# A change to a kernel

A Trainium2 kernel in raw Bass. Each change is traced through the code before it is run; then its result is given, and at the end why.

## The inputs

From the reference program:

~~~python
kernel_name = 'mk_decoder_postln_d2_seqx_r4_a55b09'
~~~

The reference program's inputs, by name, type and shape:

~~~text
x: float32 [4, 1024, 256]
ctx_1024: float32 [4, 77, 256]
L0_attn_rel_pos: float32 [1]
L0_attn_Wq: float32 [256, 256]
L0_attn_Wk: float32 [256, 256]
L0_attn_Wv: float32 [256, 256]
L0_attn_Wo: float32 [256, 256]
L0_xattn_W_out: float32 [256, 256]
L0_xattn_b_out: float32 [256]
L0_ffn_router_w: float32 [256, 64]
L0_ffn_router_b: float32 [64]
L0_ffn_w1: float32 [64, 256, 64]
L0_ffn_b1: float32 [64, 64]
L0_ffn_w2: float32 [64, 64, 256]
L0_ffn_b2: float32 [64, 256]
L0_ffn_sw1: float32 [2, 256, 512]
L0_ffn_sb1: float32 [2, 512]
L0_ffn_sw2: float32 [2, 512, 256]
L0_ffn_sb2: float32 [2, 256]
L1_attn_w_q: float32 [64, 256]
L1_attn_w_k: float32 [64, 256]
L1_attn_w_v: float32 [64, 256]
L1_attn_w_o: float32 [256, 64]
L1_attn_gate: float32 [1]
L1_attn_memory: float32 [64, 64]
L1_attn_memory_norm: float32 [64]
L1_xattn_W_q: float32 [256, 256]
L1_xattn_W_k: float32 [256, 256]
L1_xattn_W_v: float32 [256, 256]
L1_xattn_W_o: float32 [256, 256]
L1_xattn_b_o: float32 [256]
L1_ffn_router_w: float32 [8, 256]
L1_ffn_w_gate: float32 [8, 512, 256]
L1_ffn_w_up: float32 [8, 512, 256]
L1_ffn_w_down: float32 [8, 256, 512]
~~~

## The kernel

This version passes the check below. Parts that the changes do not touch are left out, as marked.

~~~python
from contextlib import ExitStack
import numpy as np
import concourse.bass as bass
from concourse import mybir
F32 = mybir.dt.float32
ALU = mybir.AluOpType
ACT = mybir.ActivationFunctionType
AX = mybir.AxisListType
P = 128
NB, SEQ, DM = 4, 1024, 256
NT = NB * SEQ
KC = DM // P
# ... lines 13 to 16 left out
RH, RD = 8, 32
MEM = 64
STEPS = SEQ // P
LN_EPS = 1e-5
CLIP = 1e-6
E0, H0, HS, ES = 64, 64, 512, 2
E1, H1, K1 = 8, 512, 2
CAP = NT + P
K0 = 8
R0 = 2 * P
PAIRS0 = (NT * K0 // R0 + E0) // 2
ROWS0 = 2 * PAIRS0 * R0
ROWS1 = NT * K1 // P + E1
ROW = DM + 4
# ... lines 31 to 40 left out
def take(nc, sems, name):
    sems.append(nc.alloc_semaphore(name))
    return sems[-1]
# ... lines 44 to 47 left out
        self.eng, self.sem, self.n = eng, sem, 0
# ... lines 49 to 55 left out
    order = []
    for n in range(STEPS + max(ahead for _, ahead, _ in sequence)):
        for stage, ahead, part in sequence:
# ... lines 59 to 86 left out
def attention_phase(nc, sems, layer, d, src, src_t, dst, dst_t, experts, prefetch, lists, listed=None, spare=None,
                    slots=None, weights=None, page_ends=None):
    first = layer == 0
    order = steady(SEQUENCE0 if first else SEQUENCE1)
    prep_jobs = [] if first else [(("key", b, 0), "narrow") for b in range(NB)]
    plan = Banks(prep_jobs + bank_jobs(order), {"wide": ["w"], "narrow": [0, 1, 2, 3]})
    score_scale = 1.0 if first else float(XD) ** -0.5
    E = experts
    TS = NB * P
    with ExitStack() as ctx:
        def sb(name, shape, dt=F32):
            return ctx.enter_context(nc.sbuf_tensor(f"{name}_{layer}", shape, dt))
        def sem(name):
            return take(nc, sems, f"{name}_{layer}")
        wide = ctx.enter_context(nc.psum_tensor(f"wide_{layer}", [P, 4, 512], F32))
        psum = {k: ctx.enter_context(nc.psum_tensor(f"bank{k}_{layer}", [P, 512], F32)) for k in range(4)}
        psum["w"] = wide
        ident = sb("ident", [P, P])
# ... lines 105 to 115 left out
        half = sb("half", [P, NB])
        eps = sb("eps", [P, NB])
# ... lines 118 to 123 left out
        stats = sb("stats", [P, 2, NB, 6])
        mv = sb("mv", [P, 2, NB, 2])
# ... lines 126 to 139 left out
            xt = sb("xt", [P, 2, KC, TS])
# ... lines 141 to 156 left out
            before = sb("before", [P, P])
# ... lines 158 to 162 left out
            base = sb("base", [P, E])
# ... lines 164 to 179 left out
            xt = sb("xt", [P, KC, TS])
# ... lines 181 to 191 left out
            before = sb("before", [P, P])
            ones_sq = sb("ones_sq", [P, P])
            list_at = sb("list_at", [P, E])
            dest = sb("dest", [P, NB, K1])
# ... lines 196 to 207 left out
            unit = sb("unit", [P, 1])
# ... lines 209 to 220 left out
        consts = sem("consts")
        ready = sem("ready")
# ... lines 223 to 226 left out
        xt_in = [sem(f"xt_in{k}") for k in range(2)] if first else None
        mv_done = [sem("mv1_done"), sem("mv2_done")]
        rstd = [sem("rstd1"), sem("rstd2")]
# ... lines 230 to 238 left out
        scattered = [sem(f"scattered{k}") for k in range(3 if first else 1)]
# ... lines 240 to 259 left out
        def blanks(i):
            most = [(NB * P * K0 * (n + 1) // R0 + E - 1) // 8 + 1 for n in range(STEPS)]
            return range(most[i - 1] if i else 0, most[i])
# ... lines 263 to 266 left out
        loads = [(ident[:], d["ident"]), (head_mask[:], d["head_mask"]), (causal[:], d["causal"]),
                 (wout[:], col(d["wout"])), (bout[:], d["bout"]), (router[:], col(d["router"])),
                 (ctx_t, d["ctx_t"].rearrange("b (c p) n -> p b c n", p=P))]
# ... lines 270 to 288 left out
        block = ctx.enter_context(nc.Block())
        @block.sync
        def _(sp):
            def load(i):
                span = slice(i * P, (i + 1) * P)
                sp.dma_start(x[:, i % 2], src[:, span, :].rearrange("b s n -> s b n")).then_inc(x_in[i % 2], 16)
# ... lines 295 to 310 left out
            for n in range(STEPS + 3):
# ... lines 312 to 321 left out
                if 0 <= i < STEPS:
# ... lines 323 to 333 left out
                    else:
                        sp.wait_ge(x2_done, NB * (i + 1))
                        sp.dma_start(out_rows[span], rows[:, :, 0, 0:DM]).then_inc(sent_rows, 16)
# ... lines 337 to 344 left out
            sp.wait_ge(sent_rows, 16 * STEPS)
            if first:
                sp.wait_ge(sent_cols, 64 * STEPS)
        @block.gpsimd
        def _(pool):
            step = Step(pool, pool_step)
            def norm_scale(which, i):
                var, mean = mv[:, which, :, 1], mv[:, which, :, 0]
                pool.wait_ge(mv_done[which], 2 * (i + 1))
# ... lines 354 to 356 left out
                nc.gpsimd.tensor_tensor(rs[:, which, 3], rs[:, which, 2], rs[:, which, 1], ALU.mult)\
                    .then_inc(rstd[which], 1)
            nc.gpsimd.memset(half[:], -0.5)
            nc.gpsimd.memset(minus[:], -1.0)
            nc.gpsimd.memset(eps[:], LN_EPS).then_inc(pool_ready, 1)
# ... lines 362 to 364 left out
            if not first:
                nc.gpsimd.memset(unit[:], 1.0).then_inc(pool_ready, 1)
                nc.gpsimd.memset(rows[:], 0.0).then_inc(pool_ready, 1)
            pool.wait_ge(pool_ready, POOL_READY - (2 if first else 0))
            pool.wait_ge(consts, 16 * len(loads))
# ... lines 370 to 373 left out
            for stage, i, part_no in order:
                if stage == "ln1":
                    norm_scale(0, i)
                    pool.wait_ge(x1_done, NB * (i + 1))
                    if i >= ahead:
                        emptied(pool, ("wout", i - ahead, 1))
                    nc.gpsimd.tensor_tensor(x1b[:, i % ahead], x[:, i % 2], bout[:].unsqueeze(1).broadcast_to([P, NB, DM]), ALU.add)\
                        .then_inc(x1b_done, 1)
                if stage == "ln2":
                    norm_scale(1, i)
                    if not first:
                        pool.wait_ge(x2_done, NB * (i + 1))
# ... lines 386 to 392 stand in the diff
                        for k in range(0, 5) if part_no == 0 else range(5, K0):
                            pool.indirect_dma_start(
                                out=lists, out_offset=bass.IndirectOffsetOnAxis(ap=slots[:, b, i, k:k + 1], axis=0),
                                in_=z2[i % 3][:, b, :], in_offset=None).then_inc(scattered[i % 3], 16)
                if stage == "rank" and not first:
                    pool.wait_ge(slot_done, i + 1)
                    pool.wait_ge(copy_done, i + 1)
                    for b in range(NB):
                        for k in range(K1):
                            at = b * K1 + k
                            pool.indirect_dma_start(
                                out=lists, out_offset=bass.IndirectOffsetOnAxis(ap=slot_u[:, at:at + 1], axis=0),
                                in_=rows[:, b, k, :], in_offset=None).then_inc(scattered[0], 16)
            if not first:
# ... lines 407 to 413 stand in the diff
                empties(nc.scalar.activation(out, in_, ACT.Copy), job)
            if not first:
                act.wait_ge(consts, 16 * len(loads))
                nc.scalar.activation(small[:, 0:1], gate[:], ACT.Exp, scale=-1.0).then_inc(gate_exp, 1)
            for job in order:
                stage, i, p = job
                pair = slice(2 * p, 2 * p + 2)
                if stage in ("v", "kt"):
                    ps = filled(act, job)
                    move((v if stage == "v" else kr)[:, pair], ps[:].rearrange("p (b n) -> p b n", b=2), job)
                if stage == "mix":
                    ps = filled(act, job)
                    move(ot[:, :, p * 2 * P:(p + 1) * 2 * P], ps[:].rearrange("p (c n) -> p c n", c=KC), job)
# ... lines 427 to 758 left out
        def _(pe):
# ... lines 760 to 785 left out
            for job in order:
# ... lines 787 to 969 left out
                if stage == "pv":
                    emptied(pe, ("sc", i, p))
                    for what in range(2):
                        for c in range(KC):
                            at = (what * KC + c) * P
# ... lines 975 to 1006 left out
                if stage == "cwt":
                    pe.wait_ge(cw_done, i + 1)
                    for b in range(NB):
                        ins = tr(out[0:E, toks(b)], cw[:, b], ident[:])
                    fills(ins, job)
                if stage == "b2":
                    emptied(pe, ("cwt", i, 0))
                    for bb in range(2):
                        ins = mm(out[:, bb * DM:(bb + 1) * DM], cwt[:, toks(2 * p + bb)], b2[:], start=True, stop=True)
                    fills(ins, job)
# ... lines 1017 to 1025 stand in the diff
        def sem(name):
# ... lines 1027 to 1041 stand in the diff
        plan_i = sb("plan_i", [1, P, 2], I32)
        x = sb("x", [P, NX, 2, 2, DM])
        xt = sb("xt", [P, 2, 2, KC, R0])
        w1s = sb("w1s", [P, NW, 2, KC, H0])
# ... lines 1046 to 1053 stand in the diff
        x_full = [sem(f"x_full{h}") for h in range(2)]
        xt_done = [sem(f"xt_done{h}") for h in range(2)]
        staged = sem("staged")
        h_full, h_done = sem("h_full"), sem("h_done")
# ... lines 1058 to 1117 stand in the diff
            def work(ins):
# ... lines 1119 to 1125 stand in the diff
                for h in range(2):
                    lanes = slice(h * H0, (h + 1) * H0)
                    e = dve.value_load(plan_i[0:1, j, h:h + 1], min_val=0, max_val=E0 - 1)
                    nc.vector.tensor_copy(w1s[:, j % NW, h], w1[:, :, bass.ds(e * H0, H0)]).then_inc(staged, 1)
# ... lines 1130 to 1186 stand in the diff
                pe.wait_ge(h_done, j + 1)
                for t in range(2):
                    for h in range(2):
                        lanes = slice(h * H0, (h + 1) * H0)
                        if j and t == 0:
                            pe.wait_ge(y_done[h], j)
                        ins = mm(yp[h][:, t * DM:(t + 1) * DM], ht[lanes, j % 2, t * P:(t + 1) * P],
# ... lines 1194 to 1358 stand in the diff
    LOOP = (ROWS1 - 2) // 2
    with ExitStack() as ctx:
        def sb(name, shape, dt=F32):
            return ctx.enter_context(nc.sbuf_tensor(f"d_{name}", shape, dt))
        def sem(name):
            return take(nc, sems, f"d_{name}")
        def bank(name):
            return ctx.enter_context(nc.psum_tensor(f"d_{name}", [P, 512], F32))
        gp, up = [bank(f"gp{k}") for k in range(2)], [bank(f"up{k}") for k in range(2)]
        xp, hp, yp, tp = bank("xp"), bank("hp"), bank("yp"), bank("tp")
        wd = sb("wd", [P, E1 * HC, DM])
        ident = sb("ident", [P, P])
        ones_sq = sb("ones_sq", [P, P])
        list_at = sb("list_at", [P, E1])
        tile_no = sb("tile_no", [P, ROWS1])
# ... lines 1374 to 1380 left out
        passed = sb("passed", [P, 2, ROWS1, E1])
# ... lines 1382 to 1385 left out
        xt = sb("xt", [P, 2, KC, P])
        gate = sb("gate", [P, 2, H1])
        h = sb("h", [P, 2, H1])
        ht = sb("ht", [P, 2, HC, P])
        y = sb("y", [P, 2, DM])
        dest = sb("dest", [P, 2], U32)
        weight = sb("weight", [P, 2])
        gspot = sb("gspot", [P, 2, 2])
        ready = sem("ready")
        seen = sem("seen")
        consts = sem("consts")
        total = sem("total")
        plan = sem("plan")
        filled = sem("filled")
        x_in = [sem(f"x_in{k}") for k in range(2)]
        x_full, xt_done = sem("x_full"), sem("xt_done")
        taken = sem("taken")
        g_full, u_full = sem("g_full"), sem("u_full")
        g_done, h_done = sem("g_done"), sem("h_done")
        h_full, ht_done = sem("h_full"), sem("ht_done")
        y_full, y_done = sem("y_full"), sem("y_done")
        sent = [sem(f"sent{k}") for k in range(2)]
        loads = [(wd[:], d["wd"].rearrange("(c p) n -> p c n", p=P)), (ident[:], d["ident"]),
                 (ones_sq[:], d["ones_sq"]), (list_at[:], d["list_at"]), (tile_no[:], d["tile_no"]),
                 (padding[:], d["padding"])]
        PLANNED = 12
        block = ctx.enter_context(nc.Block())
# ... lines 1413 to 1425 left out
            def load(k, span):
                at = sp.value_load(row_i[0:1, span], min_val=0, max_val=E1 * CAP + E1 * P - P)
                sp.dma_start(x[:, k], lists[bass.ds(at, P), :]).then_inc(x_in[k], 16)
# ... lines 1429 to 1448 left out
        def scalar_tile(act, T, k, first=False, last=False):
# ... lines 1450 to 1460 left out
        def _(act):
            act.wait_ge(x_full, 1)
            nc.scalar.activation(xt[:, 0], xp[:, 0:DM].rearrange("p (c n) -> p c n", c=KC), ACT.Copy)\
                .then_inc(xt_done, 1)
            scalar_tile(act, 0, 0, first=True)
            with act.Fori(0, LOOP) as i:
                for k in (1, 0):
                    scalar_tile(act, 2 * i + 2 - k, k)
            scalar_tile(act, ROWS1 - 1, 1, last=True)
# ... lines 1470 to 1487 left out
            def work(ins):
                step[0] += 1
                ins.then_inc(plan, 1)
                dve.wait_ge(plan, step[0])
# ... lines 1492 to 1530 left out
            def rows_in(k, n):
                pe.wait_ge(x_in[k], 16 * n + 16)
                for c in range(KC):
                    ins = tr(xp[:, c * P:(c + 1) * P], x[:, k, c * P:(c + 1) * P], ident[:])
                ins.then_inc(x_full, 1)
            def inward(T, k, at, first=False):
                e = pe.value_load(expert_i[0:1, at], min_val=0, max_val=E1 - 1)
                pe.wait_ge(xt_done, T + 1)
                if not first:
                    pe.wait_ge(h_done, T - 1)
                for out, w, full in ((gp, wg, g_full), (up, wu, u_full)):
                    for c in range(KC):
                        ins = mm(out[k][:], xt[:, k, c], w[:, c, bass.ds(e * H1, H1)], start=c == 0, stop=c == KC - 1)
                    ins.then_inc(full, 1)
# ... lines 1545 to 1551 left out
            def outward(T, k, at):
                e = pe.value_load(expert_i[0:1, at], min_val=0, max_val=E1 - 1)
                pe.wait_ge(ht_done, T + 1)
                pe.wait_ge(y_done, T)
                for c in range(HC):
                    ins = mm(yp[:, 0:DM], ht[:, k, c], wd_flat[:, bass.ds(e * (HC * DM) + c * DM, DM)],
                             start=c == 0, stop=c == HC - 1)
                ins.then_inc(y_full, 1)
# ... lines 1560 to 1575 left out
def final_phase(nc, sems, src, results, out_rows):
    with ExitStack() as ctx:
        def sb(name, shape):
            return ctx.enter_context(nc.sbuf_tensor(f"f_{name}", shape, F32))
        def sem(name):
            return take(nc, sems, f"f_{name}")
        R = 4
        x = sb("x", [P, R, SUB, DM])
        y = sb("y", [P, R, K1, SUB, DM])
        stats = sb("stats", [P, SUB, 6])
        mv = sb("mv", [P, SUB, 4])
        half = sb("half", [P, 1])
        eps = sb("eps", [P, 1])
        loaded = [sem(f"loaded{k}") for k in range(R)]
        ready = sem("ready")
        chain = sem("chain")
        mv_done, ve_done, rstd = sem("mv_done"), sem("ve_done"), sem("rstd")
        out_done, sent = sem("out_done"), [sem(f"sent{k}") for k in range(R)]
        block = ctx.enter_context(nc.Block())
# ... lines 1595 to 1597 left out
        def _(sp):
            for T in range(TILES):
                k = T % R
                if T >= R:
                    sp.wait_ge(sent[k], 16 * (T // R))
                sp.dma_start(x[:, k], tiled(src[T * TOK:(T + 1) * TOK, :])).then_inc(loaded[k], 16)
                for c in range(K1):
                    at = c * NT + T * TOK
                    sp.dma_start(y[:, k, c], tiled(results[at:at + TOK, :])).then_inc(loaded[k], 16)
        @block.scalar
        def _(act):
            for T in range(TILES):
                act.wait_ge(out_done, T + 1)
                act.dma_start(tiled(out_rows[T * TOK:(T + 1) * TOK, :]), x[:, T % R]).then_inc(sent[T % R], 16)
            for k in range(R):
                act.wait_ge(sent[k], 16 * (TILES // R))
        @block.gpsimd
        def _(pool):
            nc.gpsimd.memset(half[:], -0.5)
            nc.gpsimd.memset(eps[:], LN_EPS).then_inc(ready, 1)
            pool.wait_ge(ready, 1)
            for T in range(TILES):
                pool.wait_ge(mv_done, T + 1)
                nc.gpsimd.tensor_tensor(mv[:, :, 2], mv[:, :, 1], eps[:].broadcast_to([P, SUB]), ALU.add)\
                    .then_inc(ve_done, 1)
                pool.wait_ge(ve_done, T + 1)
                nc.gpsimd.tensor_tensor(mv[:, :, 3], mv[:, :, 2], half[:].broadcast_to([P, SUB]), ALU.pow)\
                    .then_inc(rstd, 1)
        @block.vector
        def _(dve):
            n = 0
            for T in range(TILES):
# ... lines 1630 to 1642 left out
                ins.then_inc(mv_done, 1)
                dve.wait_ge(rstd, T + 1)
# ... lines 1645 to 1647 left out
                ins.then_inc(out_done, 1)
def decoder(nc, a, out):
    def scratch(name, shape):
        return nc.dram_tensor(name, shape, F32, kind="Internal").ap()
    res1, res1_t = scratch("res1", [NT, DM]), scratch("res1_t", [DM, NT])
    lists0, results0 = scratch("lists0", [ROWS0, DM]), scratch("results0", [ROWS0, DM])
    mid = scratch("mid", [NT, DM])
    res2 = scratch("res2", [NT, DM])
    lists = scratch("lists", [E1 * CAP + E1 * P, ROW])
    results = scratch("results", [K1 * NT + 2 * E1 * P, DM])
# ... lines 1658 to 1667 left out
    with ExitStack() as ctx:
        big = ctx.enter_context(nc.sbuf_tensor("big", [P, 4 * 4096], F32))
        sems = []
        def end_phase():
            nc.clear_and_free_semaphores(sems)
            nc.all_engine_barrier()
            sems.clear()
        w_in = ctx.enter_context(nc.semaphore("w_in"))
        listed = ctx.enter_context(nc.sbuf_tensor("listed", [P, E1], F32))
        page_ends0 = ctx.enter_context(nc.sbuf_tensor("page_ends0", [P, STEPS, E0], F32))
        slots0 = ctx.enter_context(nc.sbuf_tensor("slots0", [P, NB, STEPS, K0], mybir.dt.uint32))
        weights0 = ctx.enter_context(nc.sbuf_tensor("weights0", [P, NB, STEPS, K0], F32))
        halves = [big[:, n * 8192:(n + 1) * 8192] for n in range(2)]
        as_cols = [t.rearrange("p (c n) -> p c n", c=KC) for t in halves]
        def load_layer0(sp):
            sp.dma_start(as_cols[0], a["L0_w1"].rearrange("(c p) n -> p c n", p=P)).then_inc(w_in, 16)
        def load_layer1(sp):
            for t, name in zip(as_cols, ("L1_wg", "L1_wu")):
                sp.dma_start(t, a[name].rearrange("(c p) n -> p c n", p=P)).then_inc(w_in, 16)
# ... lines 1687 to 1697 stand in the diff
        end_phase()
        gated_phase(nc, sems, dict(wd=a["L1_wd"], **{k: a[k] for k in ("ident", "ones_sq", "list_at", "tile_no",
                                                                       "padding")}),
                    as_cols[0], as_cols[1], w_in, lists, listed[:], results)
        end_phase()
        final_phase(nc, sems, res2, results, out)
def shape_constants():
    gamma = 1.0 - 2.0 ** (-5.0 - np.arange(RH))
    at = np.arange(P)
    diff = at[None, :] - at[:, None]
# ... lines 1708 to 1722 left out
        "tile_no": np.broadcast_to(np.arange(ROWS1), (P, ROWS1)),
# ... lines 1724 to 1762 left out
~~~

## The check

Each version is built for the chip and then run in the instruction-level simulator with its race detector on. The run must end, and the outputs must be finite and agree with the reference within bounds. A version can fail by a data race, a semaphore race, a deadlock, NaN or inf, wrong values, a read of memory that it has not written, or a refusal by the build. The simulator fills memory that was never written with NaN and refuses most reads of bytes that still belong to an earlier tile.

## Change 1, to the kernel above

~~~diff
--- before.py
+++ after.py
@@ -386,7 +386,7 @@
                         nc.gpsimd.tensor_tensor(rows[:, :, 1, 0:DM], rows[:, :, 0, 0:DM],
                                                 unit[:].unsqueeze(1).broadcast_to([P, NB, DM]), ALU.mult)\
                             .then_inc(copy_done, 1)
-                if stage == "put":
+                if stage == "put" and i < STEPS - 1:
                     pool.wait_ge(slot_done, i + 1)
                     pool.wait_ge(blank[i], 16 * len(blanks(i)))
                     for b in range(NB):
@@ -407,7 +407,8 @@
                 pool.wait_ge(scattered[0], 16 * NB * K1 * STEPS)
             else:
                 for k in range(3):
-                    pool.wait_ge(scattered[k], 16 * NB * K0 * len(range(k, STEPS, 3)))
+                    pool.wait_ge(scattered[k], 16 * NB * K0 * len(range(k, STEPS - 1, 3)))
+                pool.wait_ge(blank[STEPS - 1], 16 * len(blanks(STEPS - 1)))
         @block.scalar
         def _(act):
             def move(out, in_, job):
@@ -1017,9 +1018,46 @@
 TOK = 512
 SUB = TOK // P
 TILES = NT // TOK
-def expert_phase(nc, sems, d, w1, w_in, lists, page_ends, results):
+UNITS = ES * HS // P
+TOTAL = STEPS * UNITS
+PAGES_OF_STEP = [(NB * P * K0 * (s + 1)) // R0 + E0 - 1 for s in range(STEPS)]
+def feed_order():
+    begun = (PAGES_OF_STEP[0] + 1) // 2
+    order, unit, eighth = [], [0], [0]
+    def units(n):
+        for _ in range(n):
+            if unit[0] <= TOTAL:
+                order.append(("unit", unit[0]))
+                if unit[0] and unit[0] % UNITS == 0:
+                    order.append(("base", unit[0] // UNITS - 1))
+                unit[0] += 1
+    def sums(n):
+        for _ in range(n):
+            if eighth[0] < STEPS * K0:
+                order.append(("sum", eighth[0]))
+                if eighth[0] >= K0 and eighth[0] % K0 == 4:
+                    order.append(("norm", eighth[0] // K0 - 1))
+                eighth[0] += 1
+    units(13)
+    for j in range(PAIRS0):
+        order.append(("pair", j))
+        if j < begun:
+            units(1 if j % 6 == 5 else 0)
+        else:
+            units((j - begun + 1) * 4 // 7 - (j - begun) * 4 // 7)
+        if j >= begun + 2:
+            sums(1)
+    while unit[0] <= TOTAL:
+        units(1)
+        sums(1)
+    sums(STEPS * K0)
+    order.append(("norm", STEPS - 1))
+    return order
+def feed_phase(nc, sems, d, w1, w_in, lists, page_ends, results, slots, weights, last_x2, last_slots, src, src_t, dst,
+               spare):
     I32 = mybir.dt.int32
-    PAIRS, NX, NW, NY = PAIRS0, 3, 3, 3
+    PAIRS, NX, NW, NY, NG, NA = PAIRS0, 3, 3, 2, 4, 3
+    order = feed_order()
     with ExitStack() as ctx:
         def sb(name, shape, dt=F32):
             return ctx.enter_context(nc.sbuf_tensor(f"e_{name}", shape, dt))
@@ -1027,15 +1065,18 @@
             return take(nc, sems, f"e_{name}")
         def bank(name):
             return ctx.enter_context(nc.psum_tensor(f"e_{name}", [P, 512], F32))
-        xp = [[bank(f"xp{h}{k}") for k in range(2)] for h in range(2)]
-        hp = [bank(f"hp{k}") for k in range(2)]
+        xp = [bank(f"xp{h}") for h in range(2)]
+        hp = bank("hp")
         yp = [bank(f"yp{h}") for h in range(2)]
+        sp_h = bank("sp_h")
+        sp_y = [bank(f"sp_y{k}") for k in range(2)]
+        picked = spare[:, 0:NG * NB * DM].rearrange("p (g b n) -> p g b n", g=NG, b=NB)
+        acc = [spare[:, n:n + NB * DM].rearrange("p (b n) -> p b n", b=NB) for n in (4096, 5120, 7168)]
         ident = sb("ident", [P, P])
         tile_no = sb("tile_no", [P, NB * K1])
         w2 = sb("w2", [P, E0, DM + 1])
         b1 = sb("b1", [P, 2, E0 // 2])
         number = sb("number", [P, 2])
-        passed = sb("passed", [P, 2, STEPS * E0])
         sums = sb("sums", [P, 2])
         of_page_i = sb("of_page_i", [P, 2, 2], I32)
         of_page = sb("of_page", [P, 2])
@@ -1046,8 +1087,19 @@
         w2s = sb("w2s", [P, NW, DM + 1])
         ht = sb("ht", [P, 2, R0])
         y = sb("y", [P, NY, 2, 2, DM])
-        consts = sem("consts")
+        passed = y[:].rearrange("p a b c n -> p (a b c n)")[:, 0:2 * STEPS * E0].rearrange("p (h n) -> p h n", h=2)
+        sw1 = sb("sw1", [P, KC, ES * HS])
+        sw2 = sb("sw2", [P, UNITS, DM])
+        sb1 = sb("sb1", [P, UNITS])
+        sx = sb("sx", [P, 2, KC, NB * P])
+        sh = sb("sh", [P, 2, NB * P])
+        half = sb("half", [P, NB])
+        eps = sb("eps", [P, NB])
+        stats = sb("stats", [P, NB, 6])
+        mv = sb("mv", [P, 2, NB, 4])
+        consts, consts2 = sem("consts"), sem("consts2")
         w2_in = sem("w2_in")
+        put = sem("put")
         plan = sem("plan")
         turned = sem("turned")
         x_in = [sem(f"x_in{n}") for n in range(NX)]
@@ -1058,60 +1110,151 @@
         y_full = sem("y_full")
         y_done = [sem(f"y_done{h}") for h in range(2)]
         sent = [sem(f"sent{n}") for n in range(NY)]
-        loads = [(ident[:], d["ident"]), (tile_no[:], d["tile_no"].rearrange("p b k -> p (b k)"))]
+        sx_in = [sem(f"sx_in{k}") for k in range(2)]
+        acc_first = [sem(f"acc_first{k}") for k in range(NA)]
+        acc_in = [sem(f"acc_in{k}") for k in range(NA)]
+        sh_full, sh_done = sem("sh_full"), sem("sh_done")
+        sy_full, sy_used = sem("sy_full"), sem("sy_used")
+        got = [sem(f"got{g}") for g in range(NG)]
+        summed = sem("summed")
+        stats_done, mv_done, ve_done, rstd = sem("stats_done"), sem("mv_done"), sem("ve_done"), sem("rstd")
+        out_done = sem("out_done")
+        stored = [sem(f"stored{k}") for k in range(NA)]
+        ready = sem("ready")
+        loads = [(sw1[:, :, e * HS:(e + 1) * HS], d["sw1"][e].rearrange("(c p) n -> p c n", p=P)) for e in range(ES)]
+        loads += [(sw2[:], d["sw2"].rearrange("e (c p) n -> p (e c) n", p=P)), (sb1[:], d["sb1"])]
+        loads2 = [(ident[:], d["ident"]), (tile_no[:], d["tile_no"].rearrange("p b k -> p (b k)"))]
         for h in range(2):
             for q in range(2):
-                loads.append((b1[h * H0:(h + 1) * H0, q], d["b1"][q * H0:(q + 1) * H0, :]))
+                loads2.append((b1[h * H0:(h + 1) * H0, q], d["b1"][q * H0:(q + 1) * H0, :]))
         PLANNED = 7
+        by_step = src.rearrange("(b s) n -> s b n", b=NB)
+        out_by_step = dst.rearrange("(b s) n -> s b n", b=NB)
         block = ctx.enter_context(nc.Block())
         def rows_of(dram, at):
             return dram[at * R0:(at + 1) * R0, :].rearrange("(p t) n -> p t n", t=2)
         @block.sync
         def _(sp):
-            for a, b in loads:
-                sp.dma_start(a, b).then_inc(consts, 16)
-            for h in range(2):
-                sp.dma_start(w2[h * H0:(h + 1) * H0, :, 0:DM], d["w2"].rearrange("(e p) n -> p e n", p=H0))\
-                    .then_inc(w2_in, 16)
-            for j in range(PAIRS):
+            def load_shared(s):
+                for b in range(NB):
+                    at = b * SEQ + s * P
+                    sp.dma_start(sx[:, s % 2, :, b * P:(b + 1) * P],
+                                 src_t[:, at:at + P].rearrange("(c p) n -> p c n", p=P)).then_inc(sx_in[s % 2], 16)
+            def load_pair(j):
                 if j >= NX:
                     for h in range(2):
                         sp.wait_ge(x_full[h], j - NX + 1)
                 for h in range(2):
                     sp.dma_start(x[:, j % NX, h], rows_of(lists, 2 * j + h)).then_inc(x_in[j % NX], 16)
+            def store_pair(j):
+                for h in range(2):
+                    sp.wait_ge(y_done[h], j + 1)
+                    sp.dma_start(rows_of(results, 2 * j + h), y[:, j % NY, h]).then_inc(sent[j % NY], 16)
+            load_shared(0)
+            for a, b in loads:
+                sp.dma_start(a, b).then_inc(consts, 16)
+            for a, b in loads2:
+                sp.dma_start(a, b).then_inc(consts2, 16)
+            for s in range(NA):
+                sp.dma_start(acc[s], by_step[s * P:(s + 1) * P]).then_inc(acc_first[s], 16)
+            load_shared(1)
+            for h in range(2):
+                sp.dma_start(w2[h * H0:(h + 1) * H0, :, 0:DM], d["w2"].rearrange("(e p) n -> p e n", p=H0))\
+                    .then_inc(w2_in, 16)
+            shared = 2
+            sp.wait_ge(put, 16 * NB * K0)
+            for j in range(NX):
+                load_pair(j)
+            for kind, n in order:
+                if kind == "pair":
+                    if n + NX < PAIRS:
+                        load_pair(n + NX)
+                    if n:
+                        store_pair(n - 1)
+                if kind == "unit" and n and n % UNITS == 0 and shared < STEPS:
+                    sp.wait_ge(sh_full, n)
+                    load_shared(shared)
+                    shared += 1
+            store_pair(PAIRS - 1)
+            for n in range(NY):
+                sp.wait_ge(sent[n], 32 * len(range(n, PAIRS, NY)))
         @block.gpsimd
         def _(pool):
-            for j in range(PAIRS):
-                for h in range(2):
-                    pool.wait_ge(y_done[h], j + 1)
-                    pool.dma_start(rows_of(results, 2 * j + h), y[:, j % NY, h]).then_inc(sent[j % NY], 16)
-            for n in range(NY):
-                pool.wait_ge(sent[n], 32 * ((PAIRS - 1 - n) // NY + 1))
+            for b in range(NB):
+                for k in range(K0):
+                    pool.indirect_dma_start(
+                        out=lists, out_offset=bass.IndirectOffsetOnAxis(ap=last_slots[:, b, k:k + 1], axis=0),
+                        in_=last_x2[:, b, :], in_offset=None).then_inc(put, 16)
+            nc.gpsimd.memset(half[:], -0.5)
+            nc.gpsimd.memset(eps[:], LN_EPS).then_inc(ready, 1)
+            pool.wait_ge(ready, 1)
+            def scale(s):
+                pool.wait_ge(mv_done, s + 1)
+                nc.gpsimd.tensor_tensor(mv[:, s % 2, :, 2], mv[:, s % 2, :, 1], eps[:], ALU.add).then_inc(ve_done, 1)
+                pool.wait_ge(ve_done, s + 1)
+                nc.gpsimd.tensor_tensor(mv[:, s % 2, :, 3], mv[:, s % 2, :, 2], half[:], ALU.pow).then_inc(rstd, 1)
+            def store(s):
+                pool.wait_ge(out_done, s + 1)
+                pool.dma_start(out_by_step[s * P:(s + 1) * P], acc[s % NA]).then_inc(stored[s % NA], 16)
+            def load_base(s):
+                pool.wait_ge(stored[s % NA], 16 * (s // NA))
+                pool.dma_start(acc[s % NA], by_step[s * P:(s + 1) * P]).then_inc(acc_in[s % NA], 16)
+            for c in range(STEPS * K0):
+                s, k = c // K0, c % K0
+                if k == 0:
+                    for n in range(NY):
+                        pool.wait_ge(sent[n], 32 * len(range(n, (PAGES_OF_STEP[s] + 1) // 2, NY)))
+                if s >= 1 and k == 4:
+                    scale(s - 1)
+                if s >= 2 and k == 1:
+                    store(s - 2)
+                if s >= 2 and k == 3 and s - 2 + NA < STEPS:
+                    load_base(s - 2 + NA)
+                if c >= NG:
+                    pool.wait_ge(summed, c - NG + 1)
+                for b in range(NB):
+                    pool.indirect_dma_start(
+                        out=picked[:, c % NG, b, :], out_offset=None,
+                        in_=results[0:(PAGES_OF_STEP[s] + 1) // 2 * 2 * R0, :],
+                        in_offset=bass.IndirectOffsetOnAxis(ap=slots[:, b, s, k:k + 1], axis=0)).then_inc(got[c % NG], 16)
+            store(STEPS - 2)
+            scale(STEPS - 1)
+            store(STEPS - 1)
+            for k in range(NA):
+                pool.wait_ge(stored[k], 16 * len(range(k, STEPS, NA)))
         def turn_out(move, eng, h, j):
             eng.wait_ge(x_full[h], j + 1)
             move(xt[:, j % 2, h].rearrange("p c (t n) -> p t c n", t=2),
-                 xp[h][j % 2][:].rearrange("p (t c n) -> p t c n", t=2, c=KC)).then_inc(xt_done[h], 1)
+                 xp[h][:].rearrange("p (t c n) -> p t c n", t=2, c=KC)).then_inc(xt_done[h], 1)
         @block.scalar
         def _(act):
             def move(out, in_):
                 return nc.scalar.activation(out, in_, ACT.Copy)
             def rows_out(j):
                 if j >= NY:
-                    act.wait_ge(sent[j % NY], 32 * ((j - NY) // NY + 1))
+                    act.wait_ge(sent[j % NY], 32 * (j // NY))
                 for h in range(2):
                     act.wait_ge(y_full, 2 * j + h + 1)
                     move(y[:, j % NY, h], yp[h][:].rearrange("p (t n) -> p t n", t=2)).then_inc(y_done[h], 1)
-            turn_out(move, act, 1, 0)
-            for j in range(PAIRS):
-                if j + 1 < PAIRS:
-                    turn_out(move, act, 1, j + 1)
-                act.wait_ge(h_full, j + 1)
-                act.wait_ge(staged, 4 * (j + 1))
-                nc.scalar.activation(ht[:, j % 2], hp[j % 2][:, 0:R0], ACT.Silu, bias=w2s[:, j % NW, DM:DM + 1])\
-                    .then_inc(h_done, 1)
-                if j:
-                    rows_out(j - 1)
-            rows_out(PAIRS - 1)
+            act.wait_ge(consts, 16 * len(loads))
+            for kind, n in order:
+                if kind == "unit" and n < TOTAL:
+                    act.wait_ge(sh_full, n + 1)
+                    nc.scalar.activation(sh[:, n % 2], sp_h[:], ACT.Silu, bias=sb1[:, n % UNITS:n % UNITS + 1])\
+                        .then_inc(sh_done, 1)
+                if kind == "pair":
+                    if n == 0:
+                        turn_out(move, act, 1, 0)
+                    if n + 1 < PAIRS:
+                        turn_out(move, act, 1, n + 1)
+                    act.wait_ge(h_full, n + 1)
+                    act.wait_ge(staged, 4 * (n + 1))
+                    nc.scalar.activation(ht[:, n % 2], hp[:, 0:R0], ACT.Silu, bias=w2s[:, n % NW, DM:DM + 1])\
+                        .then_inc(h_done, 1)
+                    if n:
+                        rows_out(n - 1)
+                    if n == PAIRS - 1:
+                        rows_out(n)
         @block.vector
         def _(dve):
             step = [0]
@@ -1119,7 +1262,6 @@
                 step[0] += 1
                 ins.then_inc(plan, 1)
                 dve.wait_ge(plan, step[0])
-            w1_flat = w1.rearrange("p c (e n) -> p c e n", n=H0)
             def stage(j):
                 if j >= NW:
                     dve.wait_ge(y_full, 2 * (j - NW) + 2)
@@ -1130,57 +1272,94 @@
                     nc.vector.tensor_copy(w2s[lanes, j % NW],
                                           w2[lanes].rearrange("p e n -> p (e n)")[:, bass.ds(e * (DM + 1), DM + 1)])\
                         .then_inc(staged, 1)
-            dve.wait_ge(consts, 16 * len(loads))
+            dve.wait_ge(consts2, 16 * len(loads2))
             nc.vector.tensor_scalar(number[:, 0:1], tile_no[:, 0:1], 2.0, None, ALU.mult)
             work(nc.vector.tensor_scalar(number[:, 1:2], tile_no[:, 0:1], 2.0, 1.0, ALU.mult, ALU.add))
             ends = page_ends[:].rearrange("p s e -> p (s e)")
             for h in range(2):
                 ins = nc.vector.tensor_scalar(passed[:, h], ends, number[:, h:h + 1], None, ALU.is_le)
             work(ins)
-            work(nc.vector.tensor_reduce(sums[:], passed[:], AX.X, ALU.add))
+            work(nc.vector.tensor_reduce(sums[:], passed, AX.X, ALU.add))
             work(nc.vector.tensor_copy(of_page_i[:, 0], sums[:]))
             work(nc.vector.tensor_scalar(of_page_i[:, 1], of_page_i[:, 0], E0 - 1, None, ALU.bitwise_and))
             work(nc.vector.tensor_copy(of_page[:], of_page_i[:, 1]))
             dve.wait_ge(turned, 1)
-            work(nc.vector.tensor_copy(plan_i[:], hp[0][0:1, 0:2 * P].rearrange("p (h n) -> p n h", h=2)))
+            work(nc.vector.tensor_copy(plan_i[:], hp[0:1, 0:2 * P].rearrange("p (h n) -> p n h", h=2)))
             assert step[0] == PLANNED, step
-            dve.wait_ge(w2_in, 32)
-            nc.vector.tensor_copy(w2[:].rearrange("p (g q) n -> p q g n", q=2)[:, :, :, DM], b1[:]).then_inc(plan, 1)
-            dve.wait_ge(plan, PLANNED + 1)
-            dve.wait_ge(w_in, 16)
-            stage(0)
-            turn_out(nc.vector.tensor_copy, dve, 0, 0)
-            for j in range(1, PAIRS):
-                stage(j)
-                turn_out(nc.vector.tensor_copy, dve, 0, j)
+            def begin():
+                dve.wait_ge(w2_in, 32)
+                nc.vector.tensor_copy(w2[:].rearrange("p (g q) n -> p q g n", q=2)[:, :, :, DM], b1[:]).then_inc(plan, 1)
+                dve.wait_ge(plan, PLANNED + 1)
+                dve.wait_ge(w_in, 16)
+                stage(0)
+                turn_out(nc.vector.tensor_copy, dve, 0, 0)
+            for kind, n in order:
+                if kind == "pair":
+                    if n == 0:
+                        begin()
+                    if n + 1 < PAIRS:
+                        turn_out(nc.vector.tensor_copy, dve, 0, n + 1)
+                        stage(n + 1)
+                if kind == "base":
+                    dve.wait_ge(acc_in[n % NA] if n >= NA else acc_first[n], 16 * max(n // NA, 1))
+                    dve.wait_ge(sy_full, n + 1)
+                    for k in range(2):
+                        pair = slice(2 * k, 2 * k + 2)
+                        ins = nc.vector.tensor_tensor(acc[n % NA][:, pair], sp_y[k][:].rearrange("p (b n) -> p b n", b=2),
+                                                      acc[n % NA][:, pair], ALU.add)
+                    ins.then_inc(sy_used, 1)
+                if kind == "sum":
+                    s, k = n // K0, n % K0
+                    dve.wait_ge(sy_used, s + 1)
+                    if n:
+                        dve.wait_ge(summed, n)
+                    dve.wait_ge(got[n % NG], 16 * NB * (n // NG + 1))
+                    for b in range(NB):
+                        ins = nc.vector.scalar_tensor_tensor(out=acc[s % NA][:, b], in0=picked[:, n % NG, b],
+                                                             scalar=weights[:, b, s, k:k + 1], in1=acc[s % NA][:, b],
+                                                             op0=ALU.mult, op1=ALU.add)
+                    ins.then_inc(summed, 1)
+                    if k == K0 - 1:
+                        dve.wait_ge(summed, n + 1)
+                        if s:
+                            dve.wait_ge(mv_done, s)
+                        for b in range(NB):
+                            ins = nc.vector.bn_stats(stats[:, b], acc[s % NA][:, b])
+                        ins.then_inc(stats_done, 1)
+                        dve.wait_ge(stats_done, s + 1)
+                        if s >= 2:
+                            dve.wait_ge(out_done, s - 1)
+                        for b in range(NB):
+                            ins = nc.vector.bn_aggr(mv[:, s % 2, b, 0:2], stats[:, b])
+                        ins.then_inc(mv_done, 1)
+                if kind == "norm":
+                    dve.wait_ge(rstd, n + 1)
+                    for b in range(NB):
+                        ins = nc.vector.tensor_scalar(acc[n % NA][:, b], acc[n % NA][:, b], mv[:, n % 2, b, 0:1],
+                                                      mv[:, n % 2, b, 3:4], ALU.subtract, ALU.mult)
+                    ins.then_inc(out_done, 1)
         @block.tensor
         def _(pe):
             mm, tr = nc.tensor.matmul, nc.tensor.transpose
-            pe.wait_ge(consts, 16 * len(loads))
-            pe.wait_ge(plan, PLANNED - 1)
-            for h in range(2):
-                ins = tr(hp[0][0:1, h * P:(h + 1) * P], of_page[:, h:h + 1], ident[:])
-            ins.then_inc(turned, 1)
-            pe.wait_ge(plan, PLANNED)
             def rows_in(j):
                 pe.wait_ge(x_in[j % NX], 32 * (j // NX + 1))
                 for h in range(2):
-                    if j >= 2:
-                        pe.wait_ge(xt_done[h], j - 1)
+                    if j:
+                        pe.wait_ge(xt_done[h], j)
                     for t in range(2):
                         for c in range(KC):
-                            ins = tr(xp[h][j % 2][:, (t * KC + c) * P:(t * KC + c + 1) * P],
+                            ins = tr(xp[h][:, (t * KC + c) * P:(t * KC + c + 1) * P],
                                      x[:, j % NX, h, t, c * P:(c + 1) * P], ident[:])
                     ins.then_inc(x_full[h], 1)
             def inward(j):
                 pe.wait_ge(staged, 4 * (j + 1))
                 for h in range(2):
                     pe.wait_ge(xt_done[h], j + 1)
-                if j >= 2:
-                    pe.wait_ge(h_done, j - 1)
+                if j:
+                    pe.wait_ge(h_done, j)
                 for c in range(KC):
                     for h in range(2):
-                        ins = mm(hp[j % 2][h * H0:(h + 1) * H0, 0:R0], w1s[:, j % NW, h, c], xt[:, j % 2, h, c],
+                        ins = mm(hp[h * H0:(h + 1) * H0, 0:R0], w1s[:, j % NW, h, c], xt[:, j % 2, h, c],
                                  start=c == 0, stop=c == KC - 1)
                 ins.then_inc(h_full, 1)
             def outward(j):
@@ -1194,165 +1373,48 @@
                                  w2s[lanes, j % NW, 0:DM], start=True, stop=True)
                         if t:
                             ins.then_inc(y_full, 1)
-            rows_in(0)
-            for j in range(PAIRS):
-                if j + 1 < PAIRS:
-                    rows_in(j + 1)
-                inward(j)
-                if j:
-                    outward(j - 1)
-            outward(PAIRS - 1)
-def combine_phase(nc, sems, d, src, src_t, results, slots, weights, dst):
-    CH = ES * HS // P
-    with ExitStack() as ctx:
-        def sb(name, shape):
-            return ctx.enter_context(nc.sbuf_tensor(f"b_{name}", shape, F32))
-        def sem(name):
-            return take(nc, sems, f"b_{name}")
-        hp = [ctx.enter_context(nc.psum_tensor(f"b_hp{k}", [P, 512], F32)) for k in range(4)]
-        yp = [ctx.enter_context(nc.psum_tensor(f"b_yp{k}", [P, 512], F32)) for k in range(4)]
-        sw1 = sb("sw1", [P, KC, ES * HS])
-        sw2 = sb("sw2", [P, CH, DM])
-        sb1 = sb("sb1", [P, CH])
-        half = sb("half", [P, SUB])
-        eps = sb("eps", [P, SUB])
-        xt = sb("xt", [P, 2, KC, TOK])
-        xr = sb("xr", [P, 2, SUB, DM])
-        h = sb("h", [P, 4, TOK])
-        picked = sb("picked", [P, 2, SUB, K0, DM])
-        acc = sb("acc", [P, SUB, DM])
-        stats = sb("stats", [P, SUB, 6])
-        mv = sb("mv", [P, SUB, 4])
-        out = sb("out", [P, 2, SUB, DM])
-        consts = sem("consts")
-        xt_in = [sem(f"xt_in{k}") for k in range(2)]
-        row_in = [sem(f"row_in{k}") for k in range(2)]
-        got = [sem(f"got{k}") for k in range(2)]
-        h_full, h_done, h_used = sem("h_full"), sem("h_done"), sem("h_used")
-        y_full, y_used = sem("y_full"), sem("y_used")
-        summed = sem("summed")
-        mv_done, ve_done, rstd = sem("mv_done"), sem("ve_done"), sem("rstd")
-        out_done = sem("out_done")
-        sent = [sem(f"sent{k}") for k in range(2)]
-        ready = sem("ready")
-        loads = [(sw1[:, :, e * HS:(e + 1) * HS], d["sw1"][e].rearrange("(c p) n -> p c n", p=P)) for e in range(ES)]
-        loads += [(sw2[:], d["sw2"].rearrange("e (c p) n -> p (e c) n", p=P)), (sb1[:], d["sb1"])]
-        block = ctx.enter_context(nc.Block())
-        @block.sync
-        def _(sp):
-            def load(T):
-                k, span = T % 2, slice(T * TOK, (T + 1) * TOK)
-                sp.dma_start(xt[:, k], src_t[:, span].rearrange("(c p) n -> p c n", p=P)).then_inc(xt_in[k], 16)
-                sp.dma_start(xr[:, k], src[span, :].rearrange("(t p) n -> p t n", p=P)).then_inc(row_in[k], 16)
-            load(0)
-            for a, b in loads:
-                sp.dma_start(a, b).then_inc(consts, 16)
-            load(1)
-            for T in range(TILES):
-                sp.wait_ge(out_done, T + 1)
-                sp.dma_start(dst[T * TOK:(T + 1) * TOK, :].rearrange("(t p) n -> p t n", p=P), out[:, T % 2])\
-                    .then_inc(sent[T % 2], 16)
-                if T + 2 < TILES:
-                    sp.wait_ge(y_full, T + 1)
-                    load(T + 2)
-            for k in range(2):
-                sp.wait_ge(sent[k], 16 * TILES // 2)
-        @block.gpsimd
-        def _(pool):
-            def pick(T):
-                if T >= 2:
-                    pool.wait_ge(summed, (T - 1) * (K0 + 1))
-                for k in range(K0):
-                    for t in range(SUB):
-                        b, i = T // 2, (T % 2) * SUB + t
-                        pool.indirect_dma_start(
-                            out=picked[:, T % 2, t, k, :], out_offset=None, in_=results,
-                            in_offset=bass.IndirectOffsetOnAxis(ap=slots[:, b, i, k:k + 1], axis=0))\
-                            .then_inc(got[T % 2], 16)
-            nc.gpsimd.memset(half[:], -0.5)
-            nc.gpsimd.memset(eps[:], LN_EPS).then_inc(ready, 1)
-            pool.wait_ge(ready, 1)
-            pick(0)
-            for T in range(TILES):
-                if T + 1 < TILES:
-                    pick(T + 1)
-                pool.wait_ge(mv_done, T + 1)
-                nc.gpsimd.tensor_tensor(mv[:, :, 2], mv[:, :, 1], eps[:], ALU.add).then_inc(ve_done, 1)
-                pool.wait_ge(ve_done, T + 1)
-                nc.gpsimd.tensor_tensor(mv[:, :, 3], mv[:, :, 2], half[:], ALU.pow).then_inc(rstd, 1)
-        @block.scalar
-        def _(act):
-            act.wait_ge(consts, 16 * len(loads))
-            for T in range(TILES):
-                for u in range(CH):
-                    act.wait_ge(h_full, T * CH + u + 1)
-                    if T * CH + u >= 4:
-                        act.wait_ge(h_used, T * CH + u - 3)
-                    nc.scalar.activation(h[:, u % 4], hp[u % 4][:], ACT.Silu, bias=sb1[:, u:u + 1]).then_inc(h_done, 1)
-        @block.vector
-        def _(dve):
-            for T in range(TILES):
-                k = T % 2
-                dve.wait_ge(row_in[k], 16 * (T // 2 + 1))
-                dve.wait_ge(y_full, T + 1)
-                for t in range(SUB):
-                    ins = nc.vector.tensor_tensor(acc[:, t], yp[t][:, 0:DM], xr[:, k, t], ALU.add)
-                ins.then_inc(y_used, 1)
-                dve.wait_ge(y_used, T + 1)
-                dve.wait_ge(got[k], 16 * SUB * K0 * (T // 2 + 1))
-                for n in range(K0):
-                    for t in range(SUB):
-                        b, i = T // 2, (T % 2) * SUB + t
-                        ins = nc.vector.scalar_tensor_tensor(out=acc[:, t], in0=picked[:, k, t, n],
-                                                             scalar=weights[:, b, i, n:n + 1], in1=acc[:, t],
-                                                             op0=ALU.mult, op1=ALU.add)
-                    ins.then_inc(summed, 1)
-                    dve.wait_ge(summed, T * (K0 + 1) + n + 1)
-                for t in range(SUB):
-                    ins = nc.vector.bn_stats(stats[:, t], acc[:, t])
-                ins.then_inc(summed, 1)
-                dve.wait_ge(summed, (T + 1) * (K0 + 1))
-                if T:
-                    dve.wait_ge(rstd, T)
-                    dve.wait_ge(out_done, T)
-                for t in range(SUB):
-                    ins = nc.vector.bn_aggr(mv[:, t, 0:2], stats[:, t])
-                ins.then_inc(mv_done, 1)
-                dve.wait_ge(rstd, T + 1)
-                if T >= 2:
-                    dve.wait_ge(sent[k], 16 * (T // 2))
-                for t in range(SUB):
-                    ins = nc.vector.tensor_scalar(out[:, k, t], acc[:, t], mv[:, t, 0:1], mv[:, t, 3:4],
-                                                  ALU.subtract, ALU.mult)
-                ins.then_inc(out_done, 1)
-                dve.wait_ge(out_done, T + 1)
-        @block.tensor
-        def _(pe):
-            mm = nc.tensor.matmul
+            def shared_in(n):
+                s, u = n // UNITS, n % UNITS
+                if u == 0:
+                    pe.wait_ge(sx_in[s % 2], 64 * (s // 2 + 1))
+                if n:
+                    pe.wait_ge(sh_done, n)
+                for c in range(KC):
+                    ins = mm(sp_h[:], sw1[:, c, u * P:(u + 1) * P], sx[:, s % 2, c], start=c == 0, stop=c == KC - 1)
+                ins.then_inc(sh_full, 1)
+            def shared_out(n):
+                s, u = n // UNITS, n % UNITS
+                pe.wait_ge(sh_done, n + 1)
+                if u == 0 and s:
+                    pe.wait_ge(sy_used, s)
+                for b in range(NB):
+                    ins = mm(sp_y[b // 2][:, b % 2 * DM:(b % 2 + 1) * DM], sh[:, n % 2, b * P:(b + 1) * P], sw2[:, u],
+                             start=u == 0 and b % 2 == 0, stop=u == UNITS - 1, skip_group_check=True)
+                if u == UNITS - 1:
+                    ins.then_inc(sy_full, 1)
+            pe.wait_ge(consts2, 16 * len(loads2))
+            pe.wait_ge(plan, PLANNED - 1)
+            for h in range(2):
+                ins = tr(hp[0:1, h * P:(h + 1) * P], of_page[:, h:h + 1], ident[:])
+            ins.then_inc(turned, 1)
             pe.wait_ge(consts, 16 * len(loads))
-            def hidden(T, u):
-                if T * CH + u >= 4:
-                    pe.wait_ge(h_done, T * CH + u - 3)
-                for c in range(KC):
-                    ins = mm(hp[u % 4][:], sw1[:, c, u * P:(u + 1) * P], xt[:, T % 2, c], start=c == 0, stop=c == KC - 1)
-                ins.then_inc(h_full, 1)
-            def outward(T, u):
-                pe.wait_ge(h_done, T * CH + u + 1)
-                if u == 0 and T:
-                    pe.wait_ge(y_used, T)
-                for t in range(SUB):
-                    ins = mm(yp[t][:, 0:DM], h[:, u % 4, t * P:(t + 1) * P], sw2[:, u], start=u == 0, stop=u == CH - 1)
-                    if t == SUB - 2 and u == CH - 1:
-                        ins.then_inc(h_used, 1)
-                ins.then_inc(y_full if u == CH - 1 else h_used, 1)
-            LAG = 2
-            for T in range(TILES):
-                pe.wait_ge(xt_in[T % 2], 16 * (T // 2 + 1))
-                for u in range(CH + LAG):
-                    if u < CH:
-                        hidden(T, u)
-                    if u >= LAG:
-                        outward(T, u - LAG)
+            for kind, n in order:
+                if kind == "unit":
+                    if n < TOTAL:
+                        shared_in(n)
+                    if n:
+                        shared_out(n - 1)
+                if kind == "pair":
+                    if n == 0:
+                        pe.wait_ge(plan, PLANNED)
+                        rows_in(0)
+                    if n + 1 < PAIRS:
+                        rows_in(n + 1)
+                    inward(n)
+                    if n:
+                        outward(n - 1)
+                    if n == PAIRS - 1:
+                        outward(n)
 def gated_phase(nc, sems, d, wg, wu, w_in, lists, listed, results):
     HC = H1 // P
     I32, U32 = mybir.dt.int32, mybir.dt.uint32
@@ -1687,11 +1749,10 @@
         attention_phase(nc, sems, 0, layer0, a["x"], a["x_t"], res1, res1_t, E0, load_layer0, lists0, None, halves[1],
                         slots0, weights0, page_ends0)
         end_phase()
-        expert_phase(nc, sems, dict(w2=a["L0_w2"], b1=a["L0_b1"], ident=a["ident"], tile_no=a["dest"]), as_cols[0],
-                     w_in, lists0, page_ends0, results0)
-        end_phase()
-        combine_phase(nc, sems, dict(sw1=a["L0_sw1"], sw2=a["L0_sw2"], sb1=a["L0_sb1"]), res1, res1_t, results0, slots0,
-                      weights0, mid)
+        last_x2 = halves[1][:, 6144:7168].rearrange("p (b n) -> p b n", b=NB)
+        feed_phase(nc, sems, dict(w2=a["L0_w2"], b1=a["L0_b1"], ident=a["ident"], tile_no=a["dest"], sw1=a["L0_sw1"],
+                                  sw2=a["L0_sw2"], sb1=a["L0_sb1"]), as_cols[0], w_in, lists0, page_ends0, results0,
+                   slots0, weights0, last_x2, slots0[:, :, STEPS - 1], res1, res1_t, mid, halves[1])
         end_phase()
         attention_phase(nc, sems, 1, layer1, mid.rearrange("(b s) n -> b s n", b=NB), None, res2, None, E1, load_layer1,
                         lists, listed[:])
~~~

### Trace

1. Hunks in order.
- Attention gpsimd: the "put" branch is skipped for i = 7. The closing scattered waits count STEPS - 1 steps, and a wait on blank[7] is added.
- Constants: TOK, SUB and TILES stay. UNITS, TOTAL, PAGES_OF_STEP and feed_order() are new.
- feed_phase replaces expert_phase and combine_phase. PSUM holds xp0, xp1, hp, yp0, yp1, sp_h, sp_y0, sp_y1. Spare columns hold picked and acc. New SBUF: sw1, sw2, sb1, sx, sh, half, eps, stats, mv; passed becomes a view of y.
- New semaphores: consts2, put, sx_in, acc_first, acc_in, sh_*, sy_*, got, summed, the stats chain, out_done, stored, ready.
- SP stores pairs; gpsimd scatters step 7, gathers, and stores acc; scalar, vector and tensor walk `order`.
- decoder(): last_x2 is halves[1] columns 6144:7168, and one phase replaces two.

2. Constants. UNITS = 2*512//128 = 8, TOTAL = 64. PAGES_OF_STEP[s] = 16(s+1) + 63, so 79 for s = 0 and 191 for s = 7. PAIRS0 = (32768//256 + 64)//2 = 96. begun = 80//2 = 40.

3. Does it fit? PSUM: 8 banks of [P,512] fp32, exactly 8. SBUF outside the phase: big 65536, listed 32, page_ends0 2048, slots0 and weights0 1024 each, 69664 B. In the phase: w2 65792, x 12288, xt, y, sw1, sw2 and sx 8192 each, sh 4096, w1s 3072, w2s 3084, ht 2048, plan_i 1024, and about 1.3 KB of small tiles, near 133.5 KB. The total is about 203200 B against about 212,800 B. It fits with over 9 KB left.

4. Aliases in spare: picked is 0:4096, acc is 4096:5120, 5120:6144 and 7168:8192, last_x2 is 6144:7168. They are disjoint. Whether z2[7 % 3 = 1] really sits at 6144 is in lines left out. passed takes 1024 columns of y, which is y[:, 0]. The first scalar write there follows y_full, which follows the tensor engine's `pe.wait_ge(plan, PLANNED)`, after the reduce has read passed. That is ordered.

5. Are the last scatters ordered before the lists are read? There are 32 indirect DMAs, each adding 16 to put, and SP has `sp.wait_ge(put, 16 * NB * K0)` = 512, the full sum, before load_pair(0). Only the full count shows landed data, and the full count is what is waited for. The blank fills of step 7 are awaited in the attention phase.

6. Pair pipeline. rows_in(j) waits xt_done[h] >= j, and the vector and scalar engines have issued turn_out(j-1) by then. At pair 0 vector runs stage(0), turn_out(0), turn_out(1), stage(1). Tensor runs rows_in(0), rows_in(1), inward(0). No cycle appears. rows_out(2) waits sent[0] >= 32, set by store_pair(0), which SP issues at pair 1. For ht[n%2], outward(n-2) precedes inward(n) on the tensor queue and h_full n+1 orders the write. These hold.

7. Shared units. units(13) emits units 0 to 12, with base 0 after unit 8. At unit 8 tensor's shared_out(7) raises sy_full to 1. At unit 9 shared_out(8) waits sy_used >= 1, given by vector's base 0. Vector reaches base 0 after `turned`, which tensor gives before the loop. SP at unit 8 waits sh_full 8, then refills sx[0]. sp_y uses start only on b%2 == 0 at u = 0, so each bank's bits are cleared once and the second half overwrites where bits are clear. This agrees with the page "PSUM — Partial Sum Buffer" of the Trainium skill.

8. Gathers. Step 0 waits for pairs 0 to 39: sent[0] and sent[1] each reach 32*20. The slice results[0:20480] covers exactly those pairs. Sum 0 stands at pair 42, when pair 39 can be stored. Step 4 needs 72 pairs and sum 32 stands at pair 74. The pair side is in step with the gathers.

9. Does each base stand before its sums in `order`? Vector executes them in one queue, and a sum does `dve.wait_ge(sy_used, s + 1)`, while only the base branch does `ins.then_inc(sy_used, 1)`, on the same engine. So base s must precede sum 8s. Sums start at j = 42, one per pair: sum c is at pair 42 + c, for c up to 53.

10. Count of units. 13 come first. For j < 40, j = 5, 11, 17, 23, 29, 35 give 6, so 19. From j = 40 the cumulative addition is (j-39)*4//7. Base s is appended with unit 8(s+1), which is emission number 8s + 9.
- s = 0: emission 9, in the first 13. Sum 0 at pair 42. Good.
- s = 1: emission 17, at pair 23. Sum 8 at pair 50. Good.
- s = 2: emission 25 needs 6 extra, j-39 = 11, pair 50. Sum 16 at pair 58. Good.
- s = 3: emission 33 needs 14 extra, j-39 = 25, pair 64. Sum 24 at pair 66. Good, with two pairs to spare.
- s = 4: emission 41 needs 22 extra. (j-39)*4 >= 154 gives j-39 = 39, pair 78. Sum 32 stands at pair 74.

11. Check of s = 4 from the other side: at j = 74 the extra is 35*4//7 = 20, so 39 units are out, indices 0 to 38. Unit 40 and base 4 are not out. The guard in units() only limits by TOTAL, and sums() only by STEPS*K0; neither compares one with the other. The trailing `while` runs after the pair loop and cannot help.

12. What happens at sum 32? s = 4, and vector waits sy_used >= 5. Bases 0 to 3 have given 4. The fifth increment is base 4, later in vector's own in-order queue, so vector stops for ever. Tensor then stalls at rows_in for lack of xt_done[0], and scalar and SP follow. Nothing outside vector raises sy_used.

13. Can vector stop before that? Base 3 at pair 64 waits acc_in[0] >= 16 from load_base(3), issued by gpsimd at c = 19 after store(0). That needs norm 0 (after sum 12, pair 54) and summed >= 16 (sum 15, pair 57). Both precede pair 64. norm 1 comes at sum 20, whose rstd follows scale(1) at c = 20, needing summed 17. That closes too.

14. Operands: sp_y is the only PSUM input of its tensor_tensor; gpsimd touches SBUF only; stores and loads of acc go between SBUF and DRAM. acc and stats reuse is chained by summed, stats_done, mv_done, out_done and stored. No race was found before the stop.

15. Weighing: one certain fault stands, independent of schedule, namely vector waiting at sum 32 for its own later base 4. No build refusal or earlier race is seen in the printed lines. The forecast is a hang.

Verdict before the run: it deadlocks (chance of passing: 4 in 100).

### Result

The version deadlocked.

~~~text
DeadlockException: Deadlock detected!
simulate(): machine quiescent with 22 timeline(s) still parked — deadlock:
  Core 0: DVE waits for an instruction of its own.
  The program has branches, so an instruction said to be still to come may never run.
  Core 0: DVE is stuck at I-14825 (EventSemaphore, just before kernel.py:1318): e_sy_used (Sem133) is 4 and must be >= 5. DVE I-15058 (TensorTensor, kernel.py
~~~

## Trying a fix

Steps 9 to 12 found this fault. DVE is parked with `e_sy_used` at 4, needing 5: sum 32 of step 4, ahead of base 4. The DVE line is cut. `sums()` must emit every unit through UNITS * (s + 1) first, in the pair loop and the tail alike.

~~~diff
--- before.py
+++ after.py
@@ -1035,4 +1035,6 @@
         for _ in range(n):
             if eighth[0] < STEPS * K0:
+                while unit[0] <= UNITS * (eighth[0] // K0 + 1):
+                    units(1)
                 order.append(("sum", eighth[0]))
                 if eighth[0] >= K0 and eighth[0] % K0 == 4:
~~~

Bases 4, 5 and 6 now stand no later than pairs 74, 82 and 90, and base 7 before sum 56 in the tail. The opposite risk is a base too early for `load_base`: base s needs sum 8s - 10, at pair 8s + 32, and none moves ahead of that. Memory is unchanged and the units still end at TOTAL. A race in the part that never ran remains possible, but none shows in the printed chains. Chance of passing: 85 in 100.

The patched version passed the check.

The pass bears out the diagnosis; it was not run on a chip. The patch cures the fault: no sum can precede its base, in the pair loop or the tail. The phase stays merged, but units now bunch before some sums, such as 39 and 40 at pair 74. The other place is the `4 // 7` rate. The forecast's "base s needs sum 8s - 10" holds only from s = 3; earlier bases wait `acc_first`.

## Why change 1 failed

The deciding rule comes from the code and the message: one engine's later instruction cannot satisfy its earlier wait. The Trainium skill, in "PSUM — Partial Sum Buffer", gives VectorE a strict FIFO queue, so a chip would hang too. Before the change, `combine_phase` raised `y_used` and ran the sums in the same pass of its tile loop, base first.

The trace in hindsight. The forecast was right, and by the real cause. Steps 9 to 12 decided it; pairs 74 and 78, 39 units at j = 74, and 4 against 5 all recount correctly.

Step 13 has two wrong counts. "issued by gpsimd at c = 19 after store(0) ... and summed >= 16": `load_base` precedes the c = 19 wait, so the last `summed` wait before it is 15, at c = 18 (sum 14, pair 56). "scale(1) at c = 20, needing summed 17": the wait for 17 follows `scale(1)`; the one before it is 16. Its conclusion stands.

Step 4 left the place of `z2` to omitted lines. The deadlock does not settle that; the patched version keeps the same slice and passed.

To carry over. When one hand-built order list interleaves work that waits with work that signals on the same engine, compute for every step, trailing loops included, where the signalling entry and its first waiter fall. Rates that agree for the early steps can cross later, as they did here at step 4.
